# A change to a kernel

A Trainium2 kernel in Tile for eight cores. Each change is traced through the code before it is run; then its result is given, and at the end why.

## The inputs

From the reference program:

~~~python
kernel_name = 'mk_adj_ffn_d1_adj_r2_43191f'
~~~

The reference program's inputs, by name, type and shape, before any split over the cores:

~~~text
x: bfloat16 [2048, 256]
adj: bfloat16 [2048, 2048]
L0_gnn_W_neigh: bfloat16 [256, 256]
L0_gnn_b_neigh: bfloat16 [256]
L0_gnn_W_self: bfloat16 [256, 256]
L0_gnn_b_self: bfloat16 [256]
L0_ffn_Wg: bfloat16 [256, 8]
L0_ffn_bg: bfloat16 [8]
L0_ffn_W1: bfloat16 [8, 256, 1024]
L0_ffn_b1: bfloat16 [8, 1024]
L0_ffn_W2: bfloat16 [8, 1024, 256]
L0_ffn_b2: bfloat16 [8, 256]
~~~

## The kernel

This version passes the check below.

~~~python
import concourse.bass as bass
from concourse import mybir
BF = mybir.dt.bfloat16
F32 = mybir.dt.float32
ALU = mybir.AluOpType
ACT = mybir.ActivationFunctionType
ET = mybir.EngineType
ALL = [list(range(8))]
C0, C1 = 32, 64
H0, H1 = C0 // 16, C1 // 16
HH = H0 + H1
EPS = 1e-5
def input_shard_spec():
    rows = (("core_a", "core_b", "hbm"), None)
    e3 = (("core_a", "core_b", "hbm"), None, None)
    return {"x": rows, "adj": rows, "L0_ffn_W1": e3, "L0_ffn_W2": e3, "L0_ffn_b1": rows}
def kernel(tc, ins, outs):
    nc = tc.nc
    V, S, G, T, Y = nc.vector, nc.scalar, nc.gpsimd, nc.tensor, nc.sync
    with tc.sbuf_pool(name="sbuf", bufs=1) as pool, tc.psum_pool(name="psum", bufs=7) as pp, \
            tc.psum_pool(name="psd", bufs=1) as pd:
        def ps(shape, dt=F32):
            return pp.tile(shape, dt, name="ps", tag="ps")
        def sb(name, shape, dt):
            return pool.tile(shape, dt, name=name)
        hall = [sb(f"hall{t}", [128, 8, 256], BF) for t in range(2)]
        xr = [sb("xr0", [128, 8, 2, C0], BF), sb("xr1", [128, 8, 2, C1], BF)]
        yr = [sb("yr0", [128, H0, 256], BF), sb("yr1", [128, H1, 256], BF)]
        oall = [sb(f"oall{t}", [128, 8, 256], BF) for t in range(2)]
        with tc.collective(replica_groups=ALL, sems=8,
                           shared_outs=[a[:] for a in hall + xr + yr + oall]) as cc, \
                tc.manual_schedule(engines={ET.PE, ET.Activation, ET.DVE, ET.Pool, ET.SP}):
            sems = iter(cc.sems)
            def exchange(dst, src, dep, **kw):
                sem = next(sems)
                inc = cc.remote_dma_broadcast_einops(dst, src, remote_sem=sem, **kw)
                return cc.wait_inc(sem, inc, acquire=[dep])
            wn = sb("wn", [128, 2, 256], BF)
            Y.dma_start(out=wn[:], in_=ins["L0_gnn_W_neigh"].rearrange("(t p) d -> p t d", p=128))
            xs = sb("xs", [128, 2, 256], BF)
            Y.dma_start(out=xs[:], in_=ins["x"].rearrange("(t p) d -> p t d", p=128))
            adj = [sb(f"adj{q}", [128, 2, 512], BF) for q in range(4)]
            av = ins["adj"].rearrange("(t p) j -> p t j", p=128)
            for q in range(4):
                Y.dma_start(out=adj[q][:], in_=av[:, :, q * 512:(q + 1) * 512])
            ws = sb("ws", [128, 2, 256], BF)
            Y.dma_start(out=ws[:], in_=ins["L0_gnn_W_self"].rearrange("(t p) d -> p t d", p=128))
            wg = sb("wg", [128, 2, 8], BF)
            Y.dma_start(out=wg[:], in_=ins["L0_ffn_Wg"].rearrange("(t p) e -> p t e", p=128))
            gb = sb("gb", [2, 256], BF)
            Y.dma_start(out=gb[0:1, :], in_=ins["L0_gnn_b_neigh"][:].unsqueeze(0))
            Y.dma_start(out=gb[1:2, :], in_=ins["L0_gnn_b_self"][:].unsqueeze(0))
            bg = sb("bg", [1, 8], BF)
            Y.dma_start(out=bg[:], in_=ins["L0_ffn_bg"][:].unsqueeze(0))
            b2 = sb("b2", [8, 256], BF)
            Y.dma_start(out=b2[:], in_=ins["L0_ffn_b2"][:, :])
            b1s = sb("b1s", [8, 128], BF)
            Y.dma_start(out=b1s[:], in_=ins["L0_ffn_b1"].rearrange("o (t p) -> (o t) p", p=128))
            epst = sb("epst", [128, 1], F32)
            warm = sb("warm", [128, 512], BF)
            onesm = sb("onesm", [128, 128], BF)
            V.memset(warm[:], 0.0)
            V.memset(epst[:], EPS)
            V.memset(onesm[:], 1.0 / 256)
            dump = sb("dump", [128, 1], F32)
            S.activation(dump[:], epst[:], ACT.Sqrt)
            ident = sb("ident", [128, 128], BF)
            identf = sb("identf", [128, 128], F32)
            ones = sb("ones", [128, 128], BF)
            tri = sb("tri", [128, 128], BF)
            iot = sb("iot", [128, HH, 16], BF)
            G.memset(ones[:], 1.0)
            G.affine_select(out=ident[:], in_=ones[:], compare_op=ALU.is_equal, fill=0.0, base=0,
                            pattern=[[-1, 128]], channel_multiplier=1)
            G.affine_select(out=tri[:], in_=ones[:], compare_op=ALU.is_gt, fill=0.0, base=0,
                            pattern=[[1, 128]], channel_multiplier=-1)
            G.iota(iot[:], [[16, HH], [1, 16]], base=-256, channel_multiplier=0,
                   allow_small_or_imprecise_dtypes=True)
            G.tensor_copy(identf[:], ident[:])
            dps = pd.tile([128, 512], F32, name="dps")
            def busy(n, cols=256):
                for _ in range(n):
                    T.matmul(dps[:, 0:cols], warm[:, 0:128], warm[:, 0:cols], start=True, stop=True)
            busy(12, 128)
            def transposed(dst, src, eng):
                p = ps([128, 2, 256], BF)
                for a in range(2):
                    for b in range(2):
                        T.transpose(p[:, b, a * 128:(a + 1) * 128], src[:, a, b * 128:(b + 1) * 128], ident[:])
                eng(dst[:], p[:])
            def colsum(wT, name):
                p = ps([128, 256])
                for k in range(2):
                    T.matmul(p[:], ones[:], wT[:, k, :], start=k == 0, stop=k == 1)
                c = sb(name, [128, 256], F32)
                S.copy(c[:], p[:])
                return c
            wnT = sb("wnT", [128, 2, 256], BF)
            wsT = sb("wsT", [128, 2, 256], BF)
            xT = sb("xT", [128, 2, 256], BF)
            transposed(wnT, wn, S.copy)
            busy(2, 128)
            transposed(xT, xs, S.copy)
            busy(2, 128)
            sta = sb("sta", [128, 2, 6], F32)
            mva = sb("mva", [128, 2, 2], F32)
            for t in range(2):
                V.bn_stats(sta[:, t, :], xs[:, t, :])
            for t in range(2):
                V.bn_aggr(mva[:, t, :], sta[:, t, :])
            rsa = sb("rsa", [128, 2], F32)
            S.activation(rsa[:], mva[:, :, 1], ACT.Sqrt, bias=epst[:])
            V.reciprocal(rsa[:], rsa[:])
            csn = colsum(wnT, "csn")
            tmp2 = sb("tmp2", [128, 2, 256], F32)
            for t in range(2):
                V.tensor_scalar(tmp2[:, t, :], csn[:], mva[:, t, 0:1], rsa[:, t:t + 1], ALU.mult, ALU.mult)
            g = [sb(f"g{t}", [128, 256], BF) for t in range(2)]
            gp = []
            for t in range(2):
                p = ps([128, 256])
                for k in range(2):
                    T.matmul(p[:], xT[:, k, t * 128:(t + 1) * 128], wnT[:, k, :], start=k == 0, stop=k == 1)
                gp.append(p)
            for t in range(2):
                V.scalar_tensor_tensor(g[t][:], gp[t][:], rsa[:, t:t + 1], tmp2[:, t, :], ALU.mult, ALU.subtract)
                ag = exchange(hall[t][:], g[t][:], hall[t][:], repeat="R p f -> S p R f")
            adjT = [sb(f"adjT{q}", [128, 4, 256], BF) for q in range(4)]
            def adj_block(q, evac):
                p = ps([128, 4, 256], BF)
                for j in range(4):
                    for t in range(2):
                        T.transpose(p[:, j, t * 128:(t + 1) * 128], adj[q][:, t, j * 128:(j + 1) * 128], ident[:])
                evac(adjT[q][:], p[:])
            adj_block(0, V.tensor_copy)
            adj_block(1, S.copy)
            adj_block(2, V.tensor_copy)
            adj_block(3, V.tensor_copy)
            transposed(wsT, ws, S.copy)
            nmr = sb("nmr", [128, 2], F32)
            V.scalar_tensor_tensor(nmr[:], mva[:, :, 0], -1.0, rsa[:], ALU.mult, ALU.mult)
            op = [ps([128, 256]) for _ in range(2)]
            def nsum(i, half, r0=0, r1=8, first=False, last=False):
                for r in range(r0, r1):
                    b = 2 * r + half
                    T.matmul(op[i][:], adjT[b // 4][:, b % 4, i * 128:(i + 1) * 128], hall[half][:, r, :],
                             start=first and r == r0, stop=last and r == r1 - 1)
            css = colsum(wsT, "css")
            bip = ps([128, 256])
            T.matmul(bip[:], ones[0:2, :], gb[:], start=True, stop=True)
            hsv = sb("hsv", [128, 2, 256], F32)
            hs = sb("hs", [128, 2, 256], F32)
            for t in range(2):
                V.scalar_tensor_tensor(hsv[:, t, :], css[:], nmr[:, t:t + 1], bip[:], ALU.mult, ALU.add)
            gps = ps([128, 16])
            T.matmul(gps[:, 0:8], onesm[:], wg[:, 0, :], start=True, stop=False)
            T.matmul(gps[:, 0:8], onesm[:], wg[:, 1, :], start=False, stop=True)
            T.matmul(gps[:, 8:16], ones[0:1, :], bg[:], start=True, stop=True)
            wgc = sb("wgc", [128, 2, 8], F32)
            bgb = sb("bgb", [128, 8], F32)
            for t in range(2):
                V.tensor_tensor(wgc[:, t, :], wg[:, t, :], gps[:, 0:8], ALU.subtract)
            V.tensor_copy(bgb[:], gps[:, 8:16])
            b1p = ps([128, 8], BF)
            T.transpose(b1p[:], b1s[:], ident[0:8, 0:8])
            b1T = sb("b1T", [128, 8], F32)
            V.tensor_copy(b1T[:], b1p[:])
            nsum(0, 0, first=True)
            for t in range(2):
                p = ps([128, 256])
                for k in range(2):
                    T.matmul(p[:], xT[:, k, t * 128:(t + 1) * 128], wsT[:, k, :], start=k == 0, stop=k == 1)
                V.scalar_tensor_tensor(hs[:, t, :], p[:], rsa[:, t:t + 1], hsv[:, t, :], ALU.mult, ALU.add)
            dgp = ps([128, 2])
            for t in range(2):
                for b in range(16):
                    T.matmul(dgp[:, t:t + 1], adjT[b // 4][:, b % 4, t * 128:(t + 1) * 128], ones[:, 0:1],
                             start=b == 0, stop=b == 15)
            deg = sb("deg", [128, 2], F32)
            rdeg = sb("rdeg", [128, 2], F32)
            V.tensor_scalar(deg[:], dgp[:], EPS, None, ALU.add)
            V.reciprocal(rdeg[:], deg[:])
            nsum(0, 1, last=True)
            nsum(1, 0, first=True)
            w1 = sb("w1", [128, 2, 1024], BF)
            w2 = sb("w2", [128, 8, 256], BF)
            for d in (Y.dma_start(out=w1[:], in_=ins["L0_ffn_W1"].rearrange("o (k p) f -> p (o k) f", p=128)),
                      Y.dma_start(out=w2[:], in_=ins["L0_ffn_W2"].rearrange("o (k p) f -> p (o k) f", p=128))):
                tc.add_manual_dep(d.ins, ag.ins.name,
                                  mybir.DependencyInfo(mybir.DependencyClass.Sync, mybir.DependencyReason.DATA),
                                  reason="queue order")
            x1 = [sb(f"x1{t}", [128, 256], F32) for t in range(2)]
            t1 = [sb(f"t1{t}", [128, 256], F32) for t in range(2)]
            xn = [sb(f"xn{t}", [128, 256], BF) for t in range(2)]
            x1T = [sb(f"x1T{t}", [128, 2, 128], F32) for t in range(2)]
            stb = [sb(f"stb{t}", [128, 6], F32) for t in range(2)]
            mvb = [sb(f"mvb{t}", [128, 2], F32) for t in range(2)]
            rsb = [sb(f"rsb{t}", [128, 1], F32) for t in range(2)]
            lg = [sb(f"lg{t}", [128, 8], F32) for t in range(2)]
            m8 = [sb(f"m8{t}", [128, 8], F32) for t in range(2)]
            mk = [sb(f"mk{t}", [128, 8], BF) for t in range(2)]
            pm = [sb(f"pm{t}", [128, 8], F32) for t in range(2)]
            base = sb("base", [128, 8], F32)
            sd = [sb("sd0", [128, HH, 8, 16], BF), sb("sd1", [128, H1, 8, 16], BF)]
            sw = [sb("sw0", [128, HH, 8, 16], BF), sb("sw1", [128, H1, 8, 16], BF)]
            lp = [None, None]
            cp = [None, None]
            def x1_a(t):
                V.scalar_tensor_tensor(t1[t][:], op[t][:], rdeg[:, t:t + 1], hs[:, t, :], ALU.mult, ALU.add)
            def x1_b(t):
                V.scalar_tensor_tensor(x1[t][:], t1[t][:], 0.0, xs[:, t, :], ALU.max, ALU.add)
                p = ps([128, 2, 128])
                for k in range(2):
                    T.transpose(p[:, k, :], x1[t][:, k * 128:(k + 1) * 128], identf[:])
                S.copy(x1T[t][:], p[:])
            def x1_c(t):
                V.bn_stats(stb[t][:], x1[t][:])
                V.bn_aggr(mvb[t][:], stb[t][:])
                S.activation(rsb[t][:], mvb[t][:, 1:2], ACT.Sqrt, bias=epst[:])
            def logits(t):
                lp[t] = ps([128, 8])
                for k in range(2):
                    T.matmul(lp[t][:], x1T[t][:, k, :], wgc[:, k, :], start=k == 0, stop=k == 1)
            def route_a(t):
                V.reciprocal(rsb[t][:], rsb[t][:])
                G.tensor_scalar(xn[t][:], x1[t][:], mvb[t][:, 0:1], rsb[t][:], ALU.subtract, ALU.mult)
            def route_b(t):
                V.scalar_tensor_tensor(lg[t][:], lp[t][:], rsb[t][:], bgb[:], ALU.mult, ALU.add)
                V.max(m8[t][:], lg[t][:])
            def route_c(t):
                V.tensor_scalar(mk[t][:], lg[t][:], m8[t][:, 1:2], None, ALU.is_ge)
                cp[t] = ps([128, 16])
                T.matmul(cp[t][:, 0:8], tri[:], mk[t][:], start=True, stop=True)
                if t == 0:
                    T.matmul(cp[t][:, 8:16], ones[:], mk[t][:], start=True, stop=True)
            def route_d(t):
                V.scalar_tensor_tensor(pm[t][:], mk[t][:], -256.0, cp[t][:, 0:8], ALU.mult, ALU.add)
            def onehot(t, lo, hi):
                off = 0 if t == 0 else 0
                n = hi - lo
                V.tensor_tensor(sd[t][:, lo:hi],
                                iot[:, lo + off:hi + off, :].unsqueeze(2).to_broadcast([128, n, 8, 16]),
                                pm[t][:].unsqueeze(1).unsqueeze(3).to_broadcast([128, n, 8, 16]), ALU.is_equal)
            x1_a(0)
            x1_b(0)
            x1_c(0)
            nsum(1, 1, 0, 4)
            logits(0)
            route_a(0)
            route_b(0)
            route_c(0)
            nsum(1, 1, 4, 8, last=True)
            route_d(0)
            onehot(0, 0, H0)
            x1_a(1)
            x1_b(1)
            xd = [sb("xd0", [128, 8, 2, C0], BF), sb("xd1", [128, 8, 2, C1], BF)]
            def send(i):
                exchange(xr[i][:].rearrange("p r k c -> p r (k c)"), xd[i][:].rearrange("p e k c -> p e (k c)"),
                         xr[i][:], rearrange="R p S f -> S p R f")
            dp0 = [ps([128, 8, C0]) for _ in range(2)]
            for k in range(2):
                T.matmul(dp0[k][:], xn[0][:, k * 128:(k + 1) * 128],
                         sd[0][:, 0:H0].rearrange("p h e c -> p e h c"), start=True, stop=True)
                (S.copy if k else V.tensor_copy)(xd[0][:, :, k, :], dp0[k][:])
            send(0)
            x1_c(1)
            logits(1)
            route_a(1)
            route_b(1)
            route_c(1)
            V.tensor_scalar(base[:], cp[0][:, 8:16], float(C0), 0.0, ALU.subtract, ALU.max)
            route_d(1)
            V.tensor_tensor(pm[1][:], pm[1][:], base[:], ALU.add)
            onehot(1, 0, H1)
            onehot(0, H0, HH)
            busy(4, 128)
            swT = [sb("swT0", [128, HH, 128], BF), sb("swT1", [128, H1, 128], BF)]
            wT = sb("wT", [8, 2, 128], BF)
            y = [sb("y0", [128, H0, 256], BF), sb("y1", [128, H1, 256], BF)]
            hts = [sb("ht0", [128, 8, H0, 8, 16], BF), sb("ht1", [128, 8, H1, 8, 16], BF)]
            wb = [sb(f"wb{t}", [128, 8], BF) for t in range(2)]
            def up(i, f0=0, f1=8):
                hc = (H0, H1)[i]
                for f in range(f0, f1):
                    p = ps([128, 8, hc, 16])
                    for k in range(2):
                        T.matmul(p[:], w1[:, k, f * 128:(f + 1) * 128], xr[i][:, :, k, :], start=k == 0, stop=k == 1)
                    o = hts[i][:, f].rearrange("p h s c -> p s h c")
                    if f % 2 and (i or f > 3):
                        V.tensor_scalar(o, p[:], b1T[:, f:f + 1], 0.0, ALU.add, ALU.max)
                    else:
                        S.activation(o, p[:], ACT.Relu, bias=b1T[:, f:f + 1])
            def down(i):
                for j in range((H0, H1)[i]):
                    p = ps([128, 256])
                    for f in range(8):
                        T.matmul(p[:], hts[i][:, f, j].rearrange("p s c -> p (s c)"), w2[:, f, :],
                                 start=f == 0, stop=f == 7)
                    (S.copy if j % 2 else V.tensor_copy)(y[i][:, j, :], p[:])
            def back(i):
                exchange(yr[i][:], y[i][:], yr[i][:], rearrange="R (S c) h f -> S (R c) h f")
            def dispatch1():
                dp1 = [ps([128, 8, C1]) for _ in range(2)]
                for k in range(2):
                    T.matmul(dp1[k][:], xn[1][:, k * 128:(k + 1) * 128],
                             sd[1][:].rearrange("p h e c -> p e h c"), start=True, stop=False)
                    T.matmul(dp1[k][:], xn[0][:, k * 128:(k + 1) * 128],
                             sd[0][:, H0:HH].rearrange("p h e c -> p e h c"), start=False, stop=True)
                    (S.copy if k else V.tensor_copy)(xd[1][:, :, k, :], dp1[k][:])
                send(1)
            def combine_weights():
                nm = [sb(f"nm{t}", [128, 1], F32) for t in range(2)]
                ex = [sb(f"ex{t}", [128, 8], F32) for t in range(2)]
                em = [sb(f"em{t}", [128, 8], F32) for t in range(2)]
                sm = [sb(f"sm{t}", [128, 1], F32) for t in range(2)]
                for t in range(2):
                    V.tensor_scalar(nm[t][:], m8[t][:, 0:1], -1.0, None, ALU.mult)
                for t in range(2):
                    S.activation(ex[t][:], lg[t][:], ACT.Exp, bias=nm[t][:])
                for t in range(2):
                    V.scalar_tensor_tensor(em[t][:], ex[t][:], 1.0, mk[t][:], ALU.mult, ALU.mult, accum_out=sm[t][:])
                for t in range(2):
                    V.reciprocal(sm[t][:], sm[t][:])
                for t in range(2):
                    V.tensor_scalar(wb[t][:], em[t][:], sm[t][:], None, ALU.mult)
                for t in range(2):
                    n = HH if t == 0 else H1
                    G.tensor_tensor(sw[t][:], sd[t][:], wb[t][:].unsqueeze(1).unsqueeze(3).to_broadcast([128, n, 8, 16]),
                                    ALU.mult)
            def combine_mats():
                for t in range(2):
                    n = HH if t == 0 else H1
                    p = ps([128, n, 128], BF)
                    for i in range(n):
                        T.transpose(p[:, i, :], sw[t][:, i].rearrange("p e c -> p (e c)"), ident[:])
                    S.copy(swT[t][:], p[:])
                    p = ps([8, 128], BF)
                    T.transpose(p[:], wb[t][:], ident[:])
                    V.tensor_copy(wT[:, t, :], p[:])
            up(0, 0, 4)
            dispatch1()
            up(0, 4, 8)
            down(0)
            back(0)
            combine_weights()
            up(1)
            combine_mats()
            down(1)
            back(1)
            o = [sb(f"o{t}", [128, 256], BF) for t in range(2)]
            fp = [ps([128, 256]) for _ in range(2)]
            for t in range(2):
                T.matmul(fp[t][:], wT[:, t, :], b2[:], start=True, stop=False)
            for i in range(H0):
                T.matmul(fp[0][:], swT[0][:, i, :], yr[0][:, i, :], start=False, stop=False)
            busy(8)
            for t in range(2):
                for i in range(H1):
                    T.matmul(fp[t][:], swT[t][:, (H0 if t == 0 else 0) + i, :], yr[1][:, i, :],
                             start=False, stop=i == H1 - 1)
                V.tensor_tensor(o[t][:], fp[t][:], x1[t][:], ALU.add)
                exchange(oall[t][:], o[t][:], oall[t][:], repeat="R p f -> S p R f")
            ov = outs[0].rearrange("(r t p) d -> p r t d", r=8, p=128)
            for t in range(2):
                Y.dma_start(out=ov[:, :, t], in_=oall[t][:])
~~~

## The check

Each version is built for the chip and then run in the instruction-level simulator with its race detector on. The run must end, and the outputs must be finite and agree with the reference within bounds. A version can fail by a data race, a semaphore race, a deadlock, NaN or inf, wrong values, a read of memory that it has not written, or a refusal by the build. The simulator fills memory that was never written with NaN and refuses most reads of bytes that still belong to an earlier tile. Tile gives a tile its slot at its first write; tiles of one tag take their slots in the order in which the code first writes them, while other ready work may be reordered; a deadlock over slots is found when the kernel is built. The race detector takes semaphore waits and drains, with what follows from them, as order. Queue order serves between TensorE's matmuls and transposes, except in the row-tile case below; on another engine it does not order a compute instruction's write after an earlier compute instruction's read, whatever the distance. It also counts as data races, when nothing orders them, two engines on one PSUM bank and 32-partition quadrant, reads included; two matmuls from different row tiles of one tiling mode into one bank and quadrant; and two Pool instructions in which different Q7 cores both read or both write the same 16 partitions, the cores being counted from each operand's start partition. A wait on an engine's compute instruction covers its earlier compute instructions. Most reads of SBUF or PSUM bytes last written under another tensor's name are refused, padding included.

## Change 1, to the kernel above

~~~diff
--- before.py
+++ after.py
@@ -74,9 +74,14 @@
                             pattern=[[-1, 128]], channel_multiplier=1)
             G.affine_select(out=tri[:], in_=ones[:], compare_op=ALU.is_gt, fill=0.0, base=0,
                             pattern=[[1, 128]], channel_multiplier=-1)
+            G.affine_select(out=tri[:], in_=tri[:], compare_op=ALU.not_equal, fill=-256.0, base=0,
+                            pattern=[[1, 128]], channel_multiplier=-1)
             G.iota(iot[:], [[16, HH], [1, 16]], base=-256, channel_multiplier=0,
                    allow_small_or_imprecise_dtypes=True)
             G.tensor_copy(identf[:], ident[:])
+            tie = sb("tie", [128, 8], F32)
+            G.iota(tie[:], [[-1, 8]], base=0, channel_multiplier=0, allow_small_or_imprecise_dtypes=True)
+            G.tensor_scalar(tie[:], tie[:], 1e-6, None, ALU.mult)
             dps = pd.tile([128, 512], F32, name="dps")
             def busy(n, cols=256):
                 for _ in range(n):
@@ -100,8 +105,6 @@
             xT = sb("xT", [128, 2, 256], BF)
             transposed(wnT, wn, S.copy)
             busy(2, 128)
-            transposed(xT, xs, S.copy)
-            busy(2, 128)
             sta = sb("sta", [128, 2, 6], F32)
             mva = sb("mva", [128, 2, 2], F32)
             for t in range(2):
@@ -110,11 +113,10 @@
                 V.bn_aggr(mva[:, t, :], sta[:, t, :])
             rsa = sb("rsa", [128, 2], F32)
             S.activation(rsa[:], mva[:, :, 1], ACT.Sqrt, bias=epst[:])
+            transposed(xT, xs, V.tensor_copy)
             V.reciprocal(rsa[:], rsa[:])
             csn = colsum(wnT, "csn")
             tmp2 = sb("tmp2", [128, 2, 256], F32)
-            for t in range(2):
-                V.tensor_scalar(tmp2[:, t, :], csn[:], mva[:, t, 0:1], rsa[:, t:t + 1], ALU.mult, ALU.mult)
             g = [sb(f"g{t}", [128, 256], BF) for t in range(2)]
             gp = []
             for t in range(2):
@@ -123,20 +125,23 @@
                     T.matmul(p[:], xT[:, k, t * 128:(t + 1) * 128], wnT[:, k, :], start=k == 0, stop=k == 1)
                 gp.append(p)
             for t in range(2):
+                V.tensor_scalar(tmp2[:, t, :], csn[:], mva[:, t, 0:1], rsa[:, t:t + 1], ALU.mult, ALU.mult)
                 V.scalar_tensor_tensor(g[t][:], gp[t][:], rsa[:, t:t + 1], tmp2[:, t, :], ALU.mult, ALU.subtract)
                 ag = exchange(hall[t][:], g[t][:], hall[t][:], repeat="R p f -> S p R f")
             adjT = [sb(f"adjT{q}", [128, 4, 256], BF) for q in range(4)]
-            def adj_block(q, evac):
+            def adj_block(q, *evac):
                 p = ps([128, 4, 256], BF)
                 for j in range(4):
                     for t in range(2):
                         T.transpose(p[:, j, t * 128:(t + 1) * 128], adj[q][:, t, j * 128:(j + 1) * 128], ident[:])
-                evac(adjT[q][:], p[:])
-            adj_block(0, V.tensor_copy)
-            adj_block(1, S.copy)
+                n = 4 // len(evac)
+                for i, ev in enumerate(evac):
+                    ev(adjT[q][:, i * n:(i + 1) * n], p[:, i * n:(i + 1) * n])
+            adj_block(0, S.copy)
+            adj_block(1, V.tensor_copy)
             adj_block(2, V.tensor_copy)
-            adj_block(3, V.tensor_copy)
             transposed(wsT, ws, S.copy)
+            adj_block(3, S.copy, V.tensor_copy)
             nmr = sb("nmr", [128, 2], F32)
             V.scalar_tensor_tensor(nmr[:], mva[:, :, 0], -1.0, rsa[:], ALU.mult, ALU.mult)
             op = [ps([128, 256]) for _ in range(2)]
@@ -152,6 +157,23 @@
             hs = sb("hs", [128, 2, 256], F32)
             for t in range(2):
                 V.scalar_tensor_tensor(hsv[:, t, :], css[:], nmr[:, t:t + 1], bip[:], ALU.mult, ALU.add)
+            deg = sb("deg", [128, 2], F32)
+            rdeg = sb("rdeg", [128, 2], F32)
+            def self_mm(t):
+                p = ps([128, 256])
+                for k in range(2):
+                    T.matmul(p[:], xT[:, k, t * 128:(t + 1) * 128], wsT[:, k, :], start=k == 0, stop=k == 1)
+                V.scalar_tensor_tensor(hs[:, t, :], p[:], rsa[:, t:t + 1], hsv[:, t, :], ALU.mult, ALU.add)
+            def degree(t):
+                dgp = ps([128, 1])
+                for b in range(16):
+                    T.matmul(dgp[:], adjT[b // 4][:, b % 4, t * 128:(t + 1) * 128], ones[:, 0:1],
+                             start=b == 0, stop=b == 15)
+                V.tensor_scalar(deg[:, t:t + 1], dgp[:], EPS, None, ALU.add)
+                V.reciprocal(rdeg[:, t:t + 1], deg[:, t:t + 1])
+            nsum(0, 0, first=True)
+            self_mm(0)
+            degree(0)
             gps = ps([128, 16])
             T.matmul(gps[:, 0:8], onesm[:], wg[:, 0, :], start=True, stop=False)
             T.matmul(gps[:, 0:8], onesm[:], wg[:, 1, :], start=False, stop=True)
@@ -160,28 +182,15 @@
             bgb = sb("bgb", [128, 8], F32)
             for t in range(2):
                 V.tensor_tensor(wgc[:, t, :], wg[:, t, :], gps[:, 0:8], ALU.subtract)
-            V.tensor_copy(bgb[:], gps[:, 8:16])
+            V.tensor_tensor(bgb[:], gps[:, 8:16], tie[:], ALU.add)
+            nsum(0, 1, last=True)
+            nsum(1, 0, first=True)
+            self_mm(1)
+            degree(1)
             b1p = ps([128, 8], BF)
             T.transpose(b1p[:], b1s[:], ident[0:8, 0:8])
             b1T = sb("b1T", [128, 8], F32)
-            V.tensor_copy(b1T[:], b1p[:])
-            nsum(0, 0, first=True)
-            for t in range(2):
-                p = ps([128, 256])
-                for k in range(2):
-                    T.matmul(p[:], xT[:, k, t * 128:(t + 1) * 128], wsT[:, k, :], start=k == 0, stop=k == 1)
-                V.scalar_tensor_tensor(hs[:, t, :], p[:], rsa[:, t:t + 1], hsv[:, t, :], ALU.mult, ALU.add)
-            dgp = ps([128, 2])
-            for t in range(2):
-                for b in range(16):
-                    T.matmul(dgp[:, t:t + 1], adjT[b // 4][:, b % 4, t * 128:(t + 1) * 128], ones[:, 0:1],
-                             start=b == 0, stop=b == 15)
-            deg = sb("deg", [128, 2], F32)
-            rdeg = sb("rdeg", [128, 2], F32)
-            V.tensor_scalar(deg[:], dgp[:], EPS, None, ALU.add)
-            V.reciprocal(rdeg[:], deg[:])
-            nsum(0, 1, last=True)
-            nsum(1, 0, first=True)
+            S.copy(b1T[:], b1p[:])
             w1 = sb("w1", [128, 2, 1024], BF)
             w2 = sb("w2", [128, 8, 256], BF)
             for d in (Y.dma_start(out=w1[:], in_=ins["L0_ffn_W1"].rearrange("o (k p) f -> p (o k) f", p=128)),
@@ -199,8 +208,7 @@
             lg = [sb(f"lg{t}", [128, 8], F32) for t in range(2)]
             m8 = [sb(f"m8{t}", [128, 8], F32) for t in range(2)]
             mk = [sb(f"mk{t}", [128, 8], BF) for t in range(2)]
-            pm = [sb(f"pm{t}", [128, 8], F32) for t in range(2)]
-            base = sb("base", [128, 8], F32)
+            base = sb("base", [128, 8], BF)
             sd = [sb("sd0", [128, HH, 8, 16], BF), sb("sd1", [128, H1, 8, 16], BF)]
             sw = [sb("sw0", [128, HH, 8, 16], BF), sb("sw1", [128, H1, 8, 16], BF)]
             lp = [None, None]
@@ -229,18 +237,19 @@
                 V.max(m8[t][:], lg[t][:])
             def route_c(t):
                 V.tensor_scalar(mk[t][:], lg[t][:], m8[t][:, 1:2], None, ALU.is_ge)
-                cp[t] = ps([128, 16])
-                T.matmul(cp[t][:, 0:8], tri[:], mk[t][:], start=True, stop=True)
+                cp[t] = ps([128, 8])
+                T.matmul(cp[t][:], tri[:], mk[t][:], start=True, stop=t == 0)
                 if t == 0:
-                    T.matmul(cp[t][:, 8:16], ones[:], mk[t][:], start=True, stop=True)
-            def route_d(t):
-                V.scalar_tensor_tensor(pm[t][:], mk[t][:], -256.0, cp[t][:, 0:8], ALU.mult, ALU.add)
+                    cnt = ps([128, 8])
+                    T.matmul(cnt[:], ones[:], mk[t][:], start=True, stop=True)
+                    cp.append(cnt)
+                else:
+                    T.matmul(cp[t][:], ones[0:1, :], base[0:1, :], start=False, stop=True)
             def onehot(t, lo, hi):
-                off = 0 if t == 0 else 0
                 n = hi - lo
                 V.tensor_tensor(sd[t][:, lo:hi],
-                                iot[:, lo + off:hi + off, :].unsqueeze(2).to_broadcast([128, n, 8, 16]),
-                                pm[t][:].unsqueeze(1).unsqueeze(3).to_broadcast([128, n, 8, 16]), ALU.is_equal)
+                                iot[:, lo:hi, :].unsqueeze(2).to_broadcast([128, n, 8, 16]),
+                                cp[t][:].unsqueeze(1).unsqueeze(3).to_broadcast([128, n, 8, 16]), ALU.is_equal)
             x1_a(0)
             x1_b(0)
             x1_c(0)
@@ -248,12 +257,11 @@
             logits(0)
             route_a(0)
             route_b(0)
+            nsum(1, 1, 4, 8, last=True)
             route_c(0)
-            nsum(1, 1, 4, 8, last=True)
-            route_d(0)
             onehot(0, 0, H0)
             x1_a(1)
-            x1_b(1)
+            busy(2, 128)
             xd = [sb("xd0", [128, 8, 2, C0], BF), sb("xd1", [128, 8, 2, C1], BF)]
             def send(i):
                 exchange(xr[i][:].rearrange("p r k c -> p r (k c)"), xd[i][:].rearrange("p e k c -> p e (k c)"),
@@ -264,14 +272,15 @@
                          sd[0][:, 0:H0].rearrange("p h e c -> p e h c"), start=True, stop=True)
                 (S.copy if k else V.tensor_copy)(xd[0][:, :, k, :], dp0[k][:])
             send(0)
+            V.tensor_scalar(base[:], cp[2][:], float(C0), 0.0, ALU.subtract, ALU.max)
+            x1_b(1)
             x1_c(1)
+            busy(4, 128)
             logits(1)
             route_a(1)
             route_b(1)
+            busy(6, 128)
             route_c(1)
-            V.tensor_scalar(base[:], cp[0][:, 8:16], float(C0), 0.0, ALU.subtract, ALU.max)
-            route_d(1)
-            V.tensor_tensor(pm[1][:], pm[1][:], base[:], ALU.add)
             onehot(1, 0, H1)
             onehot(0, H0, HH)
             busy(4, 128)
@@ -334,7 +343,7 @@
                     p = ps([128, n, 128], BF)
                     for i in range(n):
                         T.transpose(p[:, i, :], sw[t][:, i].rearrange("p e c -> p (e c)"), ident[:])
-                    S.copy(swT[t][:], p[:])
+                    (V.tensor_copy if t else S.copy)(swT[t][:], p[:])
                     p = ps([8, 128], BF)
                     T.transpose(p[:], wb[t][:], ident[:])
                     V.tensor_copy(wT[:, t, :], p[:])
@@ -345,16 +354,15 @@
             back(0)
             combine_weights()
             up(1)
-            combine_mats()
             down(1)
             back(1)
+            combine_mats()
             o = [sb(f"o{t}", [128, 256], BF) for t in range(2)]
             fp = [ps([128, 256]) for _ in range(2)]
             for t in range(2):
                 T.matmul(fp[t][:], wT[:, t, :], b2[:], start=True, stop=False)
             for i in range(H0):
                 T.matmul(fp[0][:], swT[0][:, i, :], yr[0][:, i, :], start=False, stop=False)
-            busy(8)
             for t in range(2):
                 for i in range(H1):
                     T.matmul(fp[t][:], swT[t][:, (H0 if t == 0 else 0) + i, :], yr[1][:, i, :],
~~~

### Trace

1. The diff in order.
- `tri` gets a second, in-place `affine_select` on Pool. A new `tie` [128,8] F32 gets two Pool instructions.
- `transposed(xT, ...)` moves after the Sqrt and evacuates on Vector; one `busy` goes.
- The `tmp2` write moves into the `g` loop.
- `adj_block` takes several evacuators. Block 3 is split between `S.copy` and `V.tensor_copy`.
- `self_mm(t)` and `degree(t)` replace loops. `dgp` becomes two [128,1] tiles of tag "ps". `nsum(0, 0)` moves earlier.
- `bgb` adds `tie`; `b1T` is copied by Scalar.
- `pm` and `route_d` go and `base` becomes BF. `cp[t]` is [128,8], and a separate tile `cnt` is stored as `cp[2]`. `onehot` reads PSUM.
- `x1_b(1)` moves after `send(0)`, `busy` calls move, `swT[1]` goes to Vector, and `combine_mats` follows `back(1)`.

2. `tri` values. The first select keeps 1 where i - p > 0. The second keeps the input where i - p is not 0 and fills -256 on the diagonal. So `cp[m,e]` is the number of p < m with mk = 1, minus 256·mk[m,e]. The old `pm` was `mk * -256 + cp`, the same number. -256, 0 and 1 are exact in bf16, and sums are fp32. Samples: m = 0 selected gives -256; m = 64 with ten earlier gives -246; m = 127 unselected gives a count of at least 0, which matches no `iot` value (-256 to -161). Values agree.

3. In-place Pool access. The second select reads and writes `tri` on partitions 0-127, where the first wrote it, so core k meets only its own 16 partitions. The read after write between the two is a tracked dependency on one tile. The same holds for `G.iota(tie)` followed by `G.tensor_scalar(tie, tie)`. All `tie` bytes are written by the iota before being read. Operands are SBUF only, so Pool's lack of PSUM access does not matter here.

4. Is `tie` numerically harmful? Its values run from 0 to -7e-6. It enters through `V.tensor_tensor(bgb[:], gps[:, 8:16], tie[:], ALU.add)`, with one PSUM input. Logits shift by at most 7e-6. That changes a top-2 choice only where two gate logits lie closer than that, and the softmax weights barely move. A flip among 2048 tokens is improbable, though not excluded by the printed lines.

5. `xT` move. Scalar runs the `wnT` copy, then Sqrt, which waits for `bn_aggr` on Vector. Vector reaches `bn_aggr` without needing `xT`, then copies `xT`, then does the reciprocal. TensorE transposes `xs` after `wn`. No cycle: `gp` matmuls come later. `tmp2[:, t]` is written directly before its reader.

6. `adj_block(3, S.copy, V.tensor_copy)`. The tile is 4·256·2 = 2048 bytes, one bank. With n = 2, Scalar reads `p[:, 0:2]` and Vector reads `p[:, 2:4]`: one bank, the same quadrants. The Trainium skill's PSUM page says two engines on one bank and quadrant collide, reads against reads included. Does anything order them? Both read one tile, and Tile's bank-overlap tracking serialises any same-bank pair of two engines within a tensor, disjoint columns included. The second evacuation therefore waits for the first. With one evacuator n = 4, and the slice covers the whole tile. Outputs land in `adjT[3][:, 0:2]` and `[:, 2:4]`, covering all four columns.

7. `degree` and `self_mm`. `self_mm(0)` reads `hsv[:, 0]`, written above it, and `wsT`, transposed earlier. `degree` runs b = 0 (start) through 15 (stop) into one column, reading all `adjT`. `x1_a(0)` needs `hs[:, 0]` and `rdeg[:, 0:1]`; `x1_a(1)` needs the other halves. All four are written before. `op[0]` accumulates in its own bank, so the starts in `gps` and `dgp` cannot clear its bits.

8. `cp[1]` accumulation. `tri` × `mk[1]` starts and sets the bits of 8 columns in four quadrants. Then `ones[0:1, :]` × `base[0:1, :]`, K = 1, adds without start to the same columns. Both are bf16. Is this a row-tile collision? Both operands start at partition 0, so this is no second row position within one tiling mode. `base` is max(cnt - 32, 0), at most 96 and exact in bf16. Every row of `cnt` is equal because `ones` is full, so row 0 suffices. The sum equals old `pm[1] + base`.

9. `base` order. `cp.append(cnt)` happens once, at t = 0, making `cp[2]` valid. Vector writes `base` after `send(0)`, ahead of `route_c(1)` in code; TensorE's K = 1 matmul waits for it. `cnt` was issued in `route_c(0)`, so Vector waits on nothing later.

10. `onehot` operands. `iot` is SBUF bf16 and `cp[t]` PSUM fp32: one PSUM tensor input, broadcast with three free dimensions as `pm` was. While Vector reads `cp[0]`, TensorE may write `cnt`, in another bank.

11. Slots of tag "ps", seven. During `nsum(1, 0)`, `op[0]` and `op[1]` live, plus one temporary. At `route_c(0)`: `op[1]`, `cp[0]`, `cnt`. After `x1_a(1)`, `dp0` adds two: `cp[0]`, `cnt`, `dp0` ×2. `cnt` ends at `base`. Then `x1_b` takes one, `lp[1]` one and `cp[1]` one. `cp[0]` ends at `onehot(0, H0, HH)`, before `up`. The worst count stays below seven even with evacuations lagging, because each released tile's reader sits earlier on its queue than the next waiter. With `psd`, eight banks in all.

12. Moved tail. `combine_mats` reads `sw`, `wb` and `ident`, all written before, and writes `swT` and `wT` before the `fp` matmuls. Its bf16 tile is 6·128·2 = 1536 bytes. Nothing in `back(1)` needs it. Exchanges remain eight for `sems=8`, in the same order. Removed `busy` calls touch only `dps` and carry no waits for others.

13. Small operands. `S.copy(b1T[:], b1p[:])` reads bf16 PSUM and writes SBUF fp32, legal. SBUF changes are tens of bytes: `tie` added, two `pm` removed.

14. Weighing. Arithmetic, slots and order all close. The riskiest new access is the split evacuation of block 3 in one bank, closed by both reads naming one tile `p`, which Tile serialises. A lesser risk is a near-tie changed by `1e-6`. The forecast is a pass.

Verdict before the run: it passes the check (chance of passing: 87 in 100).

### Result

The version passed the check.

## Why change 1 passed

A near version read memory that it had not written, or went out of bounds:

~~~text
concourse.bass_interp.WorkerFailure: Worker process crashed during simulation: 2 (exit code 1), 3 (exit code 1), 4 (exit code 1), 5 (exit code 1), 6 (exit code 1), 7 (exit code 1), 8 (exit code 1)
Worker 2 raised RuntimeError: Attempt to read data for sbuf tensor hs_289 (id: 53) accessed memory that's uninitialized
(The other workers' errors are in this exception's `raised`, and on stderr.)
~~~

From that version to this one:

~~~diff
--- before.py
+++ after.py
@@ -158,5 +158,4 @@
             for t in range(2):
                 V.scalar_tensor_tensor(hsv[:, t, :], css[:], nmr[:, t:t + 1], bip[:], ALU.mult, ALU.add)
-            dgp = [ps([128, 1]) for _ in range(2)]
             deg = sb("deg", [128, 2], F32)
             rdeg = sb("rdeg", [128, 2], F32)
@@ -167,8 +166,9 @@
                 V.scalar_tensor_tensor(hs[:, t, :], p[:], rsa[:, t:t + 1], hsv[:, t, :], ALU.mult, ALU.add)
             def degree(t):
+                dgp = ps([128, 1])
                 for b in range(16):
-                    T.matmul(dgp[t][:], adjT[b // 4][:, b % 4, t * 128:(t + 1) * 128], ones[:, 0:1],
+                    T.matmul(dgp[:], adjT[b // 4][:, b % 4, t * 128:(t + 1) * 128], ones[:, 0:1],
                              start=b == 0, stop=b == 15)
-                V.tensor_scalar(deg[:, t:t + 1], dgp[t][:], EPS, None, ALU.add)
+                V.tensor_scalar(deg[:, t:t + 1], dgp[:], EPS, None, ALU.add)
                 V.reciprocal(rdeg[:, t:t + 1], deg[:, t:t + 1])
             nsum(0, 0, first=True)
@@ -186,4 +186,6 @@
             nsum(0, 1, last=True)
             nsum(1, 0, first=True)
+            self_mm(1)
+            degree(1)
             b1p = ps([128, 8], BF)
             T.transpose(b1p[:], b1s[:], ident[0:8, 0:8])
~~~

The easiest place to break is the split of work on both halves into calls. The old code filled both halves of `hs` in a `for t in range(2)` loop and wrote `deg` and `rdeg` whole. Now each half exists only if it is called: `self_mm(0)` and `degree(0)` after `nsum(0, 0, first=True)`, `self_mm(1)` and `degree(1)` after `nsum(1, 0, first=True)`.

`x1_a(1)` reads `rdeg[:, 1:2]` and `hs[:, 1, :]`. Among the printed lines, the only writer of `hs[:, 1, :]` is `self_mm(1)`, and of `rdeg[:, 1:2]` it is `degree(1)`.

The near version lacked those two calls. Its run stopped with "Attempt to read data for sbuf tensor hs_289 ... accessed memory that's uninitialized". The message names the tensor but not the reader; the only instruction that reads the unwritten half of `hs` is that of `x1_a(1)`. The other lines that differ only give `dgp` its tile inside `degree`, and do not touch `hs`. `rdeg[:, 1:2]` was unwritten too, though no message names it.

The deciding rule comes from the check: a version can fail by a read of memory that it has not written.

The other main risk is block 3, where Scalar and Vector read one PSUM bank. Both name the tile `p`, and Tile serialises two engines on one bank within a tensor.

On a chip. No chip run of this version is shown, and a pass in the simulator leaves that open.

The trace in hindsight. Step 7 decided it: "`x1_a(1)` needs the other halves. All four are written before." That holds through `self_mm(1)` and `degree(1)`, although the step quotes neither call.

One statement does not hold: step 11's count "stays below seven even with evacuations lagging". The two `gp` tiles, the four `adj_block` tiles and the `wsT` tile are seven in a row, so lagging evacuations can fill every slot. That is harmless, since the next writer then waits for a reader that needs no later slot. Recounted: 4·256·2 = 2048 bytes, 6·128·2 = 1536 bytes, `iot` -256 to -161, `base` at most 128 - 32 = 96, eight exchanges.

One claim rested on a guess: step 4's "improbable" for a changed top-2 choice. The pass shows that the outputs agreed within bounds and that the build found no deadlock; it does not show that no choice changed. It also settles step 6's shared bank for the detector.

To carry over. When a loop over halves of a buffer is split into per-half calls placed apart, check that every half a later instruction reads has its own call before that read.
